# A change to a kernel

A Trainium2 kernel in raw Bass for eight cores. Each change is traced through the code before it is run; then its result is given, and at the end why.

## The inputs

From the reference program:

~~~python
kernel_name = 'mk_seq_postln_d1_jaxref_1024_c0ec82'
~~~

The reference program's inputs, by name, type and shape, before any split over the cores:

~~~text
L0_attn_resid: float32 [8, 4096, 1024]
L0_attn_W_Q: float32 [1024, 16, 64]
L0_attn_W_K: float32 [1024, 8, 64]
L0_attn_W_V: float32 [1024, 8, 64]
L0_attn_W_out: float32 [64, 16, 1024]
L0_attn_b_out: float32 [1024]
L0_ffn_wqkv: float32 [2, 1024, 1536]
L0_ffn_q_scale: float32 [2, 64]
L0_ffn_k_scale: float32 [2, 64]
L0_ffn_wo: float32 [2, 512, 1024]
L0_ffn_ln_g: float32 [2, 1024]
L0_ffn_ln_b: float32 [2, 1024]
L0_ffn_w1: float32 [2, 1024, 5460]
L0_ffn_b1: float32 [2, 5460]
L0_ffn_w2: float32 [2, 2730, 1024]
L0_ffn_b2: float32 [2, 1024]
~~~

## The kernel

This version passes the check below. Parts that the changes do not touch are left out, as marked.

~~~python
import numpy as np
import ml_dtypes
from contextlib import ExitStack
import concourse.bass as bass
import concourse.mybir as mybir
from concourse.bass_utils import run_bass_kernel_spmd
F32 = mybir.dt.float32
BF16 = mybir.dt.bfloat16
AF = mybir.ActivationFunctionType
ALU = mybir.AluOpType
T = 4096
D = 1024
NC = 8
QB = 512
NQB = T // QB
EPS = 1e-5
XW = 4160
XO = 64
# ... lines 19 to 32 left out
        return [(4 * b + 1, 128, 384, 128, 128), (4 * b + 3, 384, 128, 0, 0)]
    return [(4 * b + 2, 256, 256, 256, 256)]
def p1_first_col(b, s):
    return 256 if s == 4 * b + 2 else 0
def p1_plan():
    steps, start = [], []
    for b in range(NQB):
        start.append(len(steps))
# ... lines 41 to 75 stand in the diff
    sems = []
    def sem(n):
        sems.append(nc.alloc_semaphore(name="p1_" + n))
        return sems[-1]
    wq_s = en(nc.sbuf_tensor("a_wq", [128, NC, D], BF16))
    wk_s = en(nc.sbuf_tensor("a_wk", [128, NC, 512], BF16))
    wv_s = en(nc.sbuf_tensor("a_wv", [128, NC, 512], BF16))
    wo_s = en(nc.sbuf_tensor("a_wo", [128, NC, D], BF16))
    bo_s = en(nc.sbuf_tensor("a_bo", [128, D], F32))
    kt = en(nc.sbuf_tensor("a_kt", [128, 4, T], BF16))
    vt = en(nc.sbuf_tensor("a_vt", [128, T // 128, 4, 192], BF16))
    qt = en(nc.sbuf_tensor("a_qt", [128, 8, 512], BF16))
# ... lines 88 to 98 stand in the diff
    ps_s = [en(nc.psum_tensor(f"a_pss{i}", [128, 2, 512], F32)) for i in range(2)]
    ps_z = [en(nc.psum_tensor(f"a_psz{i}", [128, 512], F32)) for i in range(2)]
    ps_f = [en(nc.psum_tensor(f"a_psf{i}", [128, 512], F32)) for i in range(2)]
    w_in = [sem(f"w_in{i}") for i in range(4)]
    bo_in = sem("bo_in")
    x_in = [sem(f"x_in{i}") for i in range(2)]
    xr_in = [sem(f"xr_in{i}") for i in range(4)]
    x1_out = [sem(f"x1_out{i}") for i in range(4)]
    xt_out = sem("xt_out")
# ... lines 108 to 112 left out
    z_copied = sem("z_copied")
    den_ln = sem("den_ln")
    den_inv = sem("den_inv")
    zt_done = sem("zt_done")
    f_done = sem("f_done")
    f_free = sem("f_free")
    y_var = sem("y_var")
    y_ln = sem("y_ln")
    y_rstd = sem("y_rstd")
# ... lines 122 to 130 stand in the diff
    for g, (b, p, s) in enumerate(steps):
# ... lines 132 to 137 stand in the diff
    for it in units:
# ... lines 139 to 152 stand in the diff
        @blk.gpsimd
        def _(g):
            def load_x(tile):
                if tile >= 2:
                    g.wait_ge(f_done, unit_done("AT", (tile - 2) // 4, (tile - 2) % 4))
                g.dma_start(xin[:, tile % 2, :], dr["resid"][tile * 128:(tile + 1) * 128, :]
                            ).then_inc(x_in[tile % 2], 16)
            def add_bias(b, i):
# ... lines 161 to 164 left out
            g.dma_start(wk_s[:, :, :], dr["wk"]).then_inc(w_in[0], 16)
# ... lines 166 to 168 left out
            g.dma_start(wv_s[:, :, :], dr["wv"]).then_inc(w_in[1], 16)
            for c in range(0, NC, 2):
                g.dma_start(wq_s[:, c:c + 2, :], dr["wq"][:, c:c + 2, :]).then_inc(w_in[2], 16)
            load_x(4)
            load_x(5)
            for c in range(0, NC, 2):
                g.dma_start(wo_s[:, c:c + 2, :], dr["wo"][:, c:c + 2, :]).then_inc(w_in[3], 16)
            g.wait_ge(bo_in, 16)
            for b in range(NQB + 1):
                if b >= 1:
                    for i in range(4):
                        add_bias(b - 1, i)
                for tile in range(4 * b + 6, min(4 * b + 10, 4 * NQB)):
                    load_x(tile)
        @blk.sync
        def _(sy):
            sy.dma_start(bo_s[:, :], dr["bout"]).then_inc(bo_in, 16)
            for i in range(4):
                sy.dma_start(y[:, i, :], dr["resid"][i * 128:(i + 1) * 128, :]
                             ).then_inc(xr_in[i], 16)
            for b in range(1, NQB + 1):
                for i in range(4):
                    t0 = (4 * (b - 1) + i) * 128
                    sy.wait_ge(y_norm, 4 * (b - 1) + i + 1)
                    sy.dma_start(dr["x1"][1 + t0:1 + t0 + 128, :], y[:, i, :]
                                 ).then_inc(x1_out[i], 16)
                for i in range(4):
                    if b < NQB:
                        t0 = (4 * b + i) * 128
                        sy.wait_ge(x1_out[i], 16 * b)
                        sy.wait_ge(yb_set, 4 * (b - 1) + i + 1)
                        sy.dma_start(y[:, i, :], dr["resid"][t0:t0 + 128, :]
                                     ).then_inc(xr_in[i], 16)
                for h in range(2):
                    t0 = (b - 1) * 512 + h * 256
                    sy.wait_ge(f_free, unit_done("CT", b - 1, 2 * h + 1))
                    sy.dma_start(dr["xT1"][:, XO + t0:XO + t0 + 256]
                                 .rearrange("(c p) j -> p c j", p=128), xs[:, :, :]
                                 ).then_inc(xt_out, 16)
            for i in range(4):
                sy.wait_ge(x1_out[i], 16 * NQB)
            sy.wait_ge(xt_out, 32 * NQB)
        @blk.tensor
        def _(t):
# ... lines 213 to 222 stand in the diff
                    for c in range(NC):
                        inst = t.transpose(out[:, :].bitcast(BF16)[:, c * 128:(c + 1) * 128],
                                           xin[:, tile % 2, c * 128:(c + 1) * 128],
                                           ident_bf[:, :])
                elif kind == "CT":
# ... lines 228 to 261 stand in the diff
                    t.wait_ge(e_done, g - 1)
                if s == 0:
                    t.wait_ge(f_free, unit_done("Q", b, p))
                    if p == 0:
                        t.wait_ge(f_free, unit_done("K", b, 3))
                parts = p1_step_parts(b, s)
                masked = [q for q in parts if q[4] is not None]
                for n, (k, q0, w, c0, _m) in enumerate(parts):
                    for h in range(2):
                        inst = t.matmul(ps_s[g % 2][:, h, c0:c0 + w],
# ... lines 272 to 274 left out
                for n, (_k, _q, _w, _c, m) in enumerate(masked):
                    for h in range(2):
                        inst = t.matmul(ps_s[g % 2][:, h, m:m + 128], ident_bf[:, :], mk[:, :],
                                        start=False, stop=(n == len(masked) - 1),
                                        skip_group_check=True)
                inst.then_inc(s_done, 1)
            def values(g):
                b, p, s = steps[g]
                pi = 8 * b + p
                t.wait_ge(e_done, g + 1)
                if s == 0:
# ... lines 286 to 292 stand in the diff
                        inst = t.matmul(ps_z[h][:, q0:q0 + w],
                                        vt[:, k, p // 2, h * 64:h * 64 + 128],
                                        pt[:, g % 4, h, c0:c0 + w],
                                        start=(s == 0 and n == 0),
                                        stop=(s == n_st(b) - 1), skip_group_check=True)
                inst.then_inc(pv_done, 1)
            for u in first_units:
                unit(*u)
# ... lines 301 to 318 stand in the diff
                s.wait_ge(y_var, n + 1)
                s.activation(mv[:, i, 2:3], mv[:, i, 2:3], AF.Ln).then_inc(y_ln, 1)
                s.wait_ge(y_ln, n + 1)
                s.activation(mv[:, i, 3:4], mv[:, i, 2:3], AF.Exp, scale=-0.5
                             ).then_inc(y_rstd, 1)
            for it in range(last_it + 4):
                if it < NG:
                    b, p, si = steps[it]
# ... lines 327 to 332 left out
                for pi in range(8 * NQB):
                    if pair_last[pi] + 3 == it:
                        den(pi)
                for (b, i), at in w_tile_it.items():
                    if at + 1 == it:
                        rstd(b, i)
        @blk.vector
        def _(v):
            own = Count(v_own)
            def unit_out(kind, b, i):
                n = unit_no[kind, b, i]
                src = ps_f[n % 2]
                v.wait_ge(f_done, n + 1)
                if kind == "AT":
                    if i == 0 and b >= 1:
                        v.wait_ge(f_done, unit_done("Q", b - 1, 7))
                    v.tensor_copy(xT[:, :, i * 128:(i + 1) * 128],
                                  src[:, :].bitcast(BF16).rearrange("p (c j) -> p c j", c=NC)
                                  ).then_inc(f_free, 1)
                elif kind == "CT":
                    half = 2 * b + i // 2
                    if i % 2 == 0 and half >= 1:
                        v.wait_ge(xt_out, 16 * half)
                    v.tensor_copy(xs[:, :, (i % 2) * 128:(i % 2) * 128 + 128],
                                  src[:, :].bitcast(BF16).rearrange("p (c j) -> p c j", c=NC)
                                  ).then_inc(f_free, 1)
                elif kind == "K":
                    v.tensor_copy(kt[:, i, b * 512:(b + 1) * 512], src[:, :]).then_inc(f_free, 1)
                elif kind == "V":
# ... lines 362 to 365 left out
                    ).then_inc(f_free, 1)
                elif kind == "Q":
                    if b >= 1:
                        v.wait_ge(s_done, pair_last[8 * (b - 1) + i] + 1)
                    v.tensor_copy(qt[:, i, :], src[:, :]).then_inc(f_free, 1)
                else:
                    tile, h = i // 2, i % 2
                    v.wait_ge(res_set, 4 * b + tile + 1)
                    v.tensor_tensor(y[:, tile, h * 512:(h + 1) * 512], src[:, :],
                                    y[:, tile, h * 512:(h + 1) * 512], ALU.add
                                    ).then_inc(f_free, 1)
                    v.wait_ge(f_free, n + 1)
                    v.bn_stats(st[:, tile, h * 6:h * 6 + 6], y[:, tile, h * 512:(h + 1) * 512]
                               ).then_inc(v_own, 1)
                    own.val += 1
                    if h == 1:
                        v.wait_ge(v_own, own.val)
                        v.bn_aggr(mv[:, tile, 0:2], st[:, tile, :]).then_inc(v_own, 1)
                        own.val += 1
                        v.wait_ge(v_own, own.val)
# ... lines 386 to 419 stand in the diff
                for pi in range(8 * NQB):
                    if pair_last[pi] + 2 == it:
                        z_copy(pi)
                for (b, i), at in w_tile_it.items():
                    if at + 3 == it:
                        normalize(b, i)
    ctx.close()
# ... lines 427 to 442 left out
def p2_plan():
    steps, start = [], []
    for tb in range(NQB):
        start.append(len(steps))
        for p in range(4):
            for s in range(5 if tb else 3):
                steps.append((tb, p, s))
    start.append(len(steps))
    units = {}
    def new_block(tb):
        return ([("QK", tb, m) for m in range(8)] + [("V", tb, i) for i in range(4)]
                + [("SS", tb, 0)] + [("IB", tb, m) for m in (0, 4, 1, 5, 2, 6, 3, 7)])
    for tb in range(NQB):
        qk = [("QK", tb + 1, m) for m in range(8)] if tb + 1 < NQB else []
        rest = new_block(tb + 1)[8:] if tb + 1 < NQB else []
        wo = [("W", tb - 1, i) for i in range(8)] if tb else []
        if rest and wo:
            order = (qk + [rest[0], wo[0], rest[1], wo[1], rest[4], rest[2], wo[2], rest[3], wo[3]]
                     + [rest[5], wo[4], rest[6], wo[5], rest[7], wo[6], rest[8], wo[7]] + rest[9:])
        elif rest:
            order = qk + rest[:2] + [rest[4]] + rest[2:4] + rest[5:]
        else:
            order = wo
        weight = {"QK": 8, "V": 8, "SS": 8, "IB": 1, "W": 4}
        total = sum(weight[u[0]] for u in order)
        first = 5 if not rest else 0
        n, run = start[tb + 1] - start[tb] - first, 0
        for u in order:
            units.setdefault(start[tb] + first + (run * n) // total, []).append(u)
            run += weight[u[0]]
    for i in range(8):
        units.setdefault(start[NQB] + 5 + i // 2, []).append(("W", NQB - 1, i))
    return steps, start, units, new_block(0)
def p2_inner_attention(nc, dr, layer, x_in_d, xT_d, x_out_d, ident_bf, mk_i):
    ctx = ExitStack()
    en = ctx.enter_context
    L = str(layer)
    sems = []
    def sem(n):
        sems.append(nc.alloc_semaphore(name=f"p2{L}_{n}"))
        return sems[-1]
    sb = lambda n, shape, dt: en(nc.sbuf_tensor(f"b{L}_{n}", shape, dt))
# ... lines 485 to 489 left out
    xs = sb("xs", [128, 2, NC, 512], BF16)
# ... lines 491 to 501 left out
    zc = sb("zc", [128, 2, 512], F32)
    rd = sb("rd", [128, 512], F32)
    zt = sb("zt", [128, 2, 4, 512], BF16)
    xr = sb("xr", [128, 4, D], F32)
    ps_s = [en(nc.psum_tensor(f"b{L}_pss{i}", [128, 2, 512], F32)) for i in range(2)]
    ps_z = [en(nc.psum_tensor(f"b{L}_psz{i}", [128, 512], F32)) for i in range(2)]
# ... lines 508 to 522 left out
    f_done = sem("f_done")
# ... lines 524 to 532 left out
    z_copied = sem("z_copied")
    den_ln = sem("den_ln")
    den_inv = sem("den_inv")
    zt_done = sem("zt_done")
    steps, start, units, first_units = p2_plan()
    NG = len(steps)
    last_it = max(max(units), NG + 4)
    n_st = lambda tb: 5 if tb else 3
    pair_last = [start[tb] + (p + 1) * n_st(tb) - 1 for tb in range(NQB) for p in range(4)]
    pv_at = {}
    for g, (tb, p, s) in enumerate(steps):
        pv_at.setdefault(g + 2, []).append(g)
    order = first_units + [u for it in sorted(units) for u in units[it]]
    unit_no = {u: i for i, u in enumerate(order)}
    qk_count = {u: i + 1 for i, u in enumerate(u for u in order if u[0] == "QK")}
    out_count = {u: i + 1 for i, u in enumerate(u for u in order if u[0] != "QK")}
    def out_of(kind, tb, i):
        return out_count[kind, tb, i]
    def unit_done(kind, tb, i):
        return unit_no[kind, tb, i] + 1
    with nc.Block() as blk:
        @blk.gpsimd
        def _(g):
            def fold(tb):
                g.wait_ge(tab_in[tb % 2], 16 * (tb // 2 + 1))
                for i in range(4):
                    g.tensor_scalar(tabs[:, tb % 2, i, :], tabs[:, tb % 2, i, :], sc[:, i:i + 1],
                                    None, ALU.mult).then_inc(tab_set, 1)
            def rotate(tb, m):
# ... lines 562 to 565 left out
                g.tensor_tensor(sh[:, n % 2, :], sh[:, n % 2, :], tabs[:, tb % 2, side + 1, :],
                                ALU.mult).then_inc(sh_sin, 1)
# ... lines 568 to 581 left out
            for tb in range(NQB):
# ... lines 583 to 586 left out
        def _(sy):
            def load_x(tb):
                if tb >= 2:
                    sy.wait_ge(f_done, max(unit_done("V", tb - 2, 3), unit_done("QK", tb - 2, 7)))
                c0 = XO + tb * 512
                sy.dma_start(xs[:, tb % 2, 0:4, :],
                             xT_d[0:512, c0:c0 + 512].rearrange("(c p) j -> p c j", p=128)
                             ).then_inc(x_in[tb % 2], 16)
                sy.dma_start(xs[:, tb % 2, 4:8, :],
                             xT_d[512:1024, c0 - 1:c0 + 511]
# ... lines 597 to 602 left out
            def load_res(tb, i):
                t0 = 1 + (4 * tb + i) * 128
                if tb >= 1:
                    sy.wait_ge(x_out[i], 16 * tb)
                sy.dma_start(xr[:, i, :], x_in_d[t0:t0 + 128, :]).then_inc(xr_in[i], 16)
# ... lines 608 to 616 left out
            for tb in range(NQB):
                if tb >= 1:
                    for i in range(4):
                        t0 = 1 + (4 * (tb - 1) + i) * 128
                        sy.wait_ge(f_out, out_of("W", tb - 1, 2 * i + 1))
                        sy.dma_start(x_out_d[t0:t0 + 128, :], xr[:, i, :]).then_inc(x_out[i], 16)
                if tb + 2 < NQB:
# ... lines 624 to 628 left out
            for i in range(4):
                t0 = 1 + (4 * (NQB - 1) + i) * 128
                sy.wait_ge(f_out, out_of("W", NQB - 1, 2 * i + 1))
                sy.dma_start(x_out_d[t0:t0 + 128, :], xr[:, i, :]).then_inc(x_out[i], 16)
            for i in range(4):
                sy.wait_ge(x_out[i], 16 * NQB)
        @blk.tensor
        def _(t):
            def unit(kind, tb, i):
                n = unit_no[kind, tb, i]
                out = ps_f[n % 2]
                if n >= 2:
                    before = order[n - 2]
                    if before[0] == "QK":
                        t.wait_ge(qf_set, qk_count[before])
                    else:
                        t.wait_ge(f_out, out_count[before])
                if kind in ("QK", "V"):
                    t.wait_ge(x_in[tb % 2], 32 * (tb // 2 + 1))
                if kind == "QK":
                    t.wait_ge(wq_in, 64)
                    for c in range(NC):
                        inst = t.matmul(out[:, :], w_s[:, c, i * 128:(i + 1) * 128],
                                        xs[:, tb % 2, c, :], start=(c == 0), stop=(c == NC - 1))
                elif kind == "V":
                    t.wait_ge(wv_in, 32)
                    for c in range(NC):
                        inst = t.matmul(out[:, :], xs[:, tb % 2, c, i * 128:(i + 1) * 128],
                                        w_s[:, c, 1024:1536], start=(c == 0), stop=(c == NC - 1))
                elif kind == "SS":
                    t.wait_ge(con_in, 48)
                    for m in range(8):
                        t.wait_ge(sq_set, 8 * tb + m + 1)
                        inst = t.matmul(out[:, :], sel[:, m, :], sq[:, m, :],
                                        start=(m == 0), stop=(m == 7))
                elif kind == "IB":
                    t.wait_ge(inv_zero, 1)
                    t.wait_ge(inv_set, tb + 1)
                    inst = t.matmul(out[:, :], selb[:, i, :], inv[:, :], start=True, stop=True)
                else:
                    t.wait_ge(wo_in, 32)
                    t.wait_ge(zt_done, 8 * (tb + 1))
                    tile, h = i // 2, i % 2
                    for c in range(4):
                        inst = t.matmul(out[:, :], zt[:, tb % 2, c, tile * 128:(tile + 1) * 128],
                                        wo_s[:, c, h * 512:(h + 1) * 512],
                                        start=(c == 0), stop=(c == 3))
                inst.then_inc(f_done, 1)
            def key_tile(tb, k):
                return (tb * 4 + k - 4) % 12
            def scores(g):
                tb, p, s = steps[g]
# ... lines 681 to 684 left out
                parts = p2_step_parts(tb, s)
                for n, (k, q0, w, _m, _a) in enumerate(parts):
                    slot, c0 = key_tile(tb, k), p2_column(tb, s, n, q0)
                    for h in range(2):
                        t.matmul(ps_s[g % 2][:, h, c0:c0 + w],
# ... lines 690 to 693 left out
                for n, (_k, q0, _w, m, a) in enumerate(parts):
                    for h in range(2):
                        inst = t.matmul(ps_s[g % 2][:, h, m:m + 128], ident_bf[:, :], mk_i[:, a, :],
                                        start=False, stop=(n == len(parts) - 1),
                                        skip_group_check=True)
                inst.then_inc(s_done, 1)
            def values(g):
                tb, p, s = steps[g]
                pi = 4 * tb + p
                t.wait_ge(e_done, g + 1)
                if s == 0:
                    t.wait_ge(ones_set, 1)
                    t.wait_ge(f_out, out_of("V", tb, 3))
                    if pi >= 1:
                        t.wait_ge(z_copied, 2 * pi)
                for n, (k, q0, w, _m, _a) in enumerate(p2_step_parts(tb, s)):
                    c0 = p2_column(tb, s, n, q0)
                    for h in range(2):
                        inst = t.matmul(ps_z[h][:, q0:q0 + w],
                                        vt[:, key_tile(tb, k), p, h * 64:h * 64 + 128],
                                        pt[:, g % 4, h, c0:c0 + w], start=(s == 0 and n == 0),
                                        stop=(s == n_st(tb) - 1), skip_group_check=True)
                inst.then_inc(pv_done, 1)
            for u in first_units:
                unit(*u)
            for it in range(last_it + 1):
                if it < NG:
                    scores(it)
                for u in units.get(it, []):
                    unit(*u)
                for g in pv_at.get(it, []):
                    values(g)
        @blk.scalar
        def _(s):
            def take_qk(tb, m):
                n = 8 * tb + m
                u = ("QK", tb, m)
                s.wait_ge(f_done, unit_no[u] + 1)
# ... lines 732 to 738 left out
                if tb >= 1:
                    s.wait_ge(f_done, unit_done("SS", tb - 1, 0))
                s.activation(sq[:, m, :], qf[:, n % 4, :], AF.Square).then_inc(sq_set, 1)
            def norm(tb):
                s.wait_ge(f_out, out_of("SS", tb, 0))
                s.activation(ssr[:, :], ssr[:, :], AF.Ln).then_inc(ss_ln, 1)
                s.wait_ge(ss_ln, tb + 1)
                s.wait_ge(inv_zero, 1)
                if tb >= 1:
                    s.wait_ge(f_done, unit_done("IB", tb - 1, 7))
                s.activation(inv[0:16, :], ssr[:, :], AF.Exp, scale=-0.5).then_inc(inv_set, 1)
            def den(pi):
                s.wait_ge(z_copied, 2 * (pi + 1))
                if pi >= 1:
                    s.wait_ge(zt_done, 2 * pi)
                s.activation(rd[0:64, :], zc[64:128, 0, :], AF.Ln).then_inc(den_ln, 1)
                s.activation(rd[64:128, :], zc[0:64, 1, :], AF.Ln).then_inc(den_ln, 1)
                s.wait_ge(den_ln, 2 * (pi + 1))
                s.activation(rd[:, :], rd[:, :], AF.Exp, scale=-1.0).then_inc(den_inv, 1)
            for kind, tb, i in first_units:
                if kind == "QK":
                    take_qk(tb, i)
                elif kind == "SS":
                    norm(tb)
            for it in range(last_it + 4):
                if it < NG:
                    tb, p, si = steps[it]
# ... lines 766 to 771 left out
                for kind, tb, i in units.get(it - 1, []):
# ... lines 773 to 781 left out
        def _(v):
            def unit_out(kind, tb, i):
                n = unit_no[kind, tb, i]
                src = ps_f[n % 2]
                if kind == "QK":
# ... lines 787 to 791 left out
                    v.tensor_tensor(t1[:, i, :], qf[:, k % 4, :], tabs[:, tb % 2, 2 * (i // 4), :],
                                    ALU.mult).then_inc(t1_set, 1)
# ... lines 794 to 798 left out
                v.wait_ge(f_done, n + 1)
# ... lines 800 to 812 left out
                elif kind == "IB":
# ... lines 814 to 817 left out
                    v.tensor_tensor(dest, src[:, :], t1[:, i, :], ALU.mult).then_inc(f_out, 1)
# ... lines 819 to 824 left out
            def z_copy(pi):
                v.wait_ge(pv_done, pair_last[pi] + 1)
                if pi >= 1:
                    v.wait_ge(zt_done, 2 * pi)
                for h in range(2):
                    v.tensor_copy(zc[:, h, :], ps_z[h][:, :]).then_inc(z_copied, 1)
            def z_scale(pi):
                tb, p = pi // 4, pi % 4
                v.wait_ge(den_inv, pi + 1)
                if tb >= 2:
                    v.wait_ge(f_done, unit_done("W", tb - 2, 7))
                v.tensor_tensor(zt[0:64, tb % 2, p, :], zc[0:64, 0, :], rd[0:64, :], ALU.mult
                                ).then_inc(zt_done, 1)
                v.tensor_tensor(zt[64:128, tb % 2, p, :], zc[64:128, 1, :], rd[64:128, :], ALU.mult
                                ).then_inc(zt_done, 1)
# ... lines 840 to 857 left out
NW = 12
# ... lines 859 to 870 left out
def p3_inner_ffn(nc, dr, layer, x_in_d, x_out_d, xT_out_d, x1_d, out_d, ident_bf):
    ctx = ExitStack()
    en = ctx.enter_context
    L = str(layer)
    final = out_d is not None
    sems = []
    def sem(n):
        sems.append(nc.alloc_semaphore(name=f"p3{L}_{n}"))
        return sems[-1]
    sb = lambda n, shape, dt: en(nc.sbuf_tensor(f"c{L}_{n}", shape, dt))
# ... lines 881 to 897 left out
    else:
        yb = sb("yb", [128, 2, D], BF16)
        xs = sb("xs", [128, 2, NC, 128], BF16)
    ps = [en(nc.psum_tensor(f"c{L}_ps{i}", [128, 512], F32)) for i in range(6)]
    ps_t = [en(nc.psum_tensor(f"c{L}_pst{i}", [128, 512], F32)) for i in range(2)]
# ... lines 903 to 919 left out
    if final:
# ... lines 921 to 926 left out
        y_norm = sem("y_norm")
    else:
        yb_set = sem("yb_set")
        xt_out = [sem(f"xt_out{i}") for i in range(2)]
# ... lines 931 to 945 left out
    def unit_done(*u):
        return unit_no[u] + 1
    with nc.Block() as blk:
        @blk.gpsimd
        def _(g):
            def load_w1(n):
                q, j, a = n // (2 * NJ), (n % (2 * NJ)) // 2, n % 2
                if n >= NW:
                    old = n - NW
                    g.wait_ge(m_done, unit_done("ga"[old % 2], old // (2 * NJ),
# ... lines 956 to 987 left out
        def _(sy):
# ... lines 989 to 996 left out
            def load_y(n):
                if n >= NY:
                    sy.wait_ge(y_out[n % NY], 16 * (n // NY))
                if n >= NY and not final:
                    sy.wait_ge(yb_set, n - NY + 1)
# ... lines 1002 to 1008 left out
            def store_y(n):
                if final:
                    sy.wait_ge(y_norm, n + 1)
# ... lines 1012 to 1017 left out
            def store_xT(n):
                sy.wait_ge(tr_out, tr_no["x", n // NT, n % NT] + 1)
                sy.dma_start(xT_out_d[:, XO + n * 128:XO + (n + 1) * 128]
                             .rearrange("(c p) j -> p c j", p=128), xs[:, n % 2, :, :]
                             ).then_inc(xt_out[n % 2], 16)
# ... lines 1023 to 1031 left out
            for q in range(NB):
# ... lines 1033 to 1035 left out
                for i in range(NT):
# ... lines 1037 to 1041 left out
                    if not final and i >= 2:
                        store_xT(n - 2)
                    store_y(n)
                if not final:
                    store_xT(q * NT + NT - 2)
                    store_xT(q * NT + NT - 1)
            for i in range(NY):
                sy.wait_ge(y_out[i], 16 * (NB * NT // NY))
            if not final:
                for i in range(2):
                    sy.wait_ge(xt_out[i], 16 * (NB * NT // 2))
        @blk.tensor
        def _(t):
# ... lines 1055 to 1061 left out
            def up(kind, q, j, h):
# ... lines 1063 to 1067 left out
                for c in range(NC):
                    inst = t.matmul(ps[n % 6][:, :], w1_s[:, w % NW, c, :],
                                    hn[:, c, h * 512:(h + 1) * 512],
                                    start=(c == 0), stop=(c == NC - 1))
                inst.then_inc(m_done, 1)
            def down(q, i, h):
# ... lines 1074 to 1076 left out
                for j in range(NJ):
                    if i == 0 and h == 0:
                        t.wait_ge(m_out, out_count["a", q, j, 1])
                    inst = t.matmul(ps[n % 6][:, :], h2[:, j, i * 128:(i + 1) * 128],
                                    w2_s[:, j, h * 512:(h + 1) * 512],
                                    start=(j == 0), stop=(j == NJ - 1))
                inst.then_inc(m_done, 1)
            def turn(kind, q, i):
                n = tr_no[kind, q, i]
                src = hb if kind == "h" else yb
                if kind == "h":
                    t.wait_ge(hb_set, q * NT + i + 1)
                else:
                    t.wait_ge(yb_set, q * NT + i + 1)
                if n >= 2:
                    t.wait_ge(tr_out, n - 1)
                for c in range(NC):
                    inst = t.transpose(ps_t[n % 2][:, :].bitcast(BF16)[:, c * 128:(c + 1) * 128],
                                       src[:, i % 2, c * 128:(c + 1) * 128], ident_bf[:, :])
                inst.then_inc(tr_done, 1)
# ... lines 1097 to 1113 left out
        def _(s):
            def rstd(n):
                s.wait_ge(h_var, n + 1)
                s.activation(hmv[:, n % 2, 2:3], hmv[:, n % 2, 2:3], AF.Ln).then_inc(h_ln, 1)
# ... lines 1118 to 1120 left out
            def turned(kind, q, i):
# ... lines 1122 to 1124 left out
                if kind == "h":
                    s.wait_ge(con_in, 48)
                    if q >= 1:
                        s.wait_ge(m_done, unit_done("a", q - 1, NJ - 1, 1))
                    for c in range(NC):
                        inst = s.activation(hn[:, c, i * 128:(i + 1) * 128],
                                            src[:, c * 128:(c + 1) * 128], AF.Identity,
                                            scale=gb[:, 0, c:c + 1], bias=gb[:, 1, c:c + 1])
                else:
                    m = q * NT + i
                    if m >= 2:
                        s.wait_ge(xt_out[m % 2], 16 * (m // 2))
                    inst = s.activation(xs[:, m % 2, :, :],
                                        src.rearrange("p (c j) -> p c j", c=NC), AF.Identity)
                inst.then_inc(tr_out, 1)
# ... lines 1140 to 1147 left out
            def out_rstd(n):
                s.wait_ge(y_var, n + 1)
                s.activation(ymv[:, n % 2, 2:3], ymv[:, n % 2, 2:3], AF.Ln).then_inc(y_ln, 1)
# ... lines 1151 to 1174 left out
        def _(v):
# ... lines 1176 to 1191 left out
            def h_norm(n):
# ... lines 1193 to 1195 left out
                v.tensor_scalar(hb[:, n % 2, :], h_s[:, n % NH, :], hmv[:, n % 2, 0:1],
                                hmv[:, n % 2, 3:4], ALU.subtract, ALU.mult).then_inc(hb_set, 1)
            def gate(q, j, h):
# ... lines 1199 to 1201 left out
                if q >= 1 and j == 0:
                    v.wait_ge(m_done, unit_done("y", q - 1, NT - 1, 1))
                v.scalar_tensor_tensor(h2[:, j, h * 512:(h + 1) * 512], ps[unit_no[u] % 6][:, :],
                                       b1c[:, 0, j:j + 1], glu[:, (g_count["g", q, j, h] - 1) % 4, :],
                                       ALU.add, ALU.mult).then_inc(m_out, 1)
            def residual(q, i, h):
# ... lines 1208 to 1214 left out
                if final:
                    if n >= 2 and h == 0:
                        v.wait_ge(y_norm, n - 1)
# ... lines 1218 to 1227 left out
            def out_norm(n):
                v.wait_ge(y_rstd, n + 1)
                v.tensor_scalar(y[:, n % NY, :], y[:, n % NY, :], ymv[:, n % 2, 0:1],
                                ymv[:, n % 2, 3:4], ALU.subtract, ALU.mult).then_inc(y_norm, 1)
            def to_bf(n):
                if n >= 2:
                    v.wait_ge(tr_done, tr_no["x", (n - 2) // NT, (n - 2) % NT] + 1)
                v.tensor_copy(yb[:, n % 2, :], y[:, n % NY, :]).then_inc(yb_set, 1)
# ... lines 1236 to 1262 left out
def STAGE_IN():
    made = {"p1": ("x1", "xT1"), "p20": ("x2",), "p30": ("x3", "xT3"), "p21": ("x4",)}
    return {t: t.replace("T", "") for s, ts in made.items() if s not in STAGES for t in ts}
def build_program():
    nc = bass.Bass("TRN2", target_bir_lowering=False)
    def given(name, shape, dt=F32):
        return nc.dram_tensor(name, shape, dt, kind="ExternalInput").ap()
# ... lines 1270 to 1278 left out
        return nc.dram_tensor(name, shape, dt, kind=kind).ap()
    dr = {}
# ... lines 1281 to 1288 left out
    dr["x1"] = between("x1", [T + 1, D], F32, "p1", "p20", "p31")
    dr["xT1"] = between("xT1", [D, XW], BF16, "p1", "p20")
# ... lines 1291 to 1298 left out
    la = [dict(dr, wqkv=given(f"wqkv{l}", [128, NC, 1536]), wo_i=given(f"wo_i{l}", [128, 4, D]),
               sc=given(f"sc{l}", [128, 4]), w1=given(f"w1_{l}", [2 * NJ, 128, NC, 128]),
               w2=given(f"w2_{l}", [128, NJ, D]), b1=given(f"b1_{l}", [128, 2, NJ]),
               gb=given(f"gb{l}", [128, 2, NC]), b2=given(f"b2_{l}", [128, D]))
          for l in range(2)]
    out = between("out", [T, D], F32, "p31", "p61")
    with ExitStack() as ctx:
        en = ctx.enter_context
# ... lines 1307 to 1338 stand in the diff
            p1_outer_attention(nc, dr, ident_bf, mk_do)
        if "p20" in STAGES:
            p2_inner_attention(nc, la[0], 0, dr["x1"], dr["xT1"], dr["x2"], ident_bf, mk_i)
        if "p30" in STAGES:
            p3_inner_ffn(nc, la[0], 0, dr["x2"], dr["x3"], dr["xT3"], None, None, ident_bf)
        if "p21" in STAGES:
            p2_inner_attention(nc, la[1], 1, dr["x3"], dr["xT3"], dr["x4"], ident_bf, mk_i)
        if "p31" in STAGES:
            p3_inner_ffn(nc, la[1], 1, dr["x4"], None, None, dr["x1"], out, ident_bf)
# ... lines 1348 to 1420 left out
~~~

## The check

Each version is built for the chip and then run in the instruction-level simulator with its race detector on. The run must end, and the outputs must be finite and agree with the reference within bounds. A version can fail by a data race, a semaphore race, a deadlock, NaN or inf, wrong values, a read of memory that it has not written, or a refusal by the build. The simulator fills memory that was never written with NaN and refuses most reads of bytes that still belong to an earlier tile.

## Change 1, to the kernel above

~~~diff
--- before.py
+++ after.py
@@ -41,35 +41,45 @@
         for p in range(8):
             for s in range(4 * b + 3):
                 steps.append((b, p, s))
-    n_it = len(steps)
-    start.append(n_it)
-    units = {}
-    def put(it, unit):
-        units.setdefault(it, []).append(unit)
-    for b in range(NQB + 1):
-        i0 = start[b]
-        n = 4 * b + 3 if b < NQB else 4
-        if 1 <= b < NQB:
-            put(i0, ("Q", b, 7))
-        if b >= 1:
-            for i in range(8):
-                put(i0 + 6 + (i * max(n, 8)) // 8 if b < NQB else i0 + 6 + i // 2, ("W", b - 1, i))
-        if b + 1 < NQB:
-            for i in range(4):
-                put(i0 + n - 1 if b else i0, ("AT", b + 1, i))
-            rest = [("K", b + 1, i) for i in range(4)] + [("V", b + 1, i) for i in range(4)]
-            if b >= 1:
-                rest = rest[:2] + [("CT", b - 1, i) for i in range(4)] + rest[2:]
-            first = n if b else 1
-            span = 8 * n - first
-            for i, unit in enumerate(rest):
-                put(i0 + first + (i * span) // len(rest), unit)
-            for p in range(7):
-                put(i0 + (p + 1) * n, ("Q", b + 1, p))
-        elif b >= 1:
-            for i in range(4):
-                put(i0 + n + i * n if b < NQB else i0 + 14 + i, ("CT", b - 1, i))
-    return steps, start, units
+    start.append(len(steps))
+    parts = {}
+    def put(it, unit, c0=0, c1=NC):
+        parts.setdefault(it, []).append((unit, c0, c1))
+    def spread(its, group):
+        pieces = []
+        for u in group:
+            n = 1 if u[0] in ("AT", "CT") else NC
+            pieces += [(u, c) for c in range(n)]
+        for i, (u, c) in enumerate(pieces):
+            it = its[(i * len(its)) // len(pieces)]
+            if u[0] in ("AT", "CT"):
+                put(it, u)
+            elif it in parts and parts[it][-1][0] == u and parts[it][-1][2] == c:
+                parts[it][-1] = (u, parts[it][-1][1], c + 1)
+            else:
+                put(it, u, c, c + 1)
+    for b in range(NQB):
+        nxt, bef = b + 1 < NQB, b >= 1
+        n = 4 * b + 3
+        K = [("K", b + 1, i) for i in range(4)] if nxt else []
+        V = [("V", b + 1, i) for i in range(4)] if nxt else []
+        AT = [("AT", b + 1, i) for i in range(4)] if nxt else []
+        W = [("W", b - 1, i) for i in range(8)] if bef else []
+        CT = [("CT", b - 1, i) for i in range(4)] if bef else []
+        groups = [AT + K[0:2], W[0:2], W[2:4] + CT[0:1], W[4:6] + CT[1:2], W[6:8] + CT[2:3],
+                  K[2:4] + CT[3:4], V[0:2], V[2:4]]
+        for p in range(8):
+            i0 = start[b] + p * n + 2
+            if p == 0 and bef:
+                put(i0, ("Q", b, 7))
+            elif p >= 1 and nxt:
+                put(i0, ("Q", b + 1, p - 1))
+            spread(range(i0 + 1, i0 + n) if n > 3 else range(i0, i0 + n), groups[p])
+    for i in range(8):
+        put(start[NQB] + 6 + i // 2, ("W", NQB - 1, i))
+    for i in range(4):
+        put(start[NQB] + 14 + i, ("CT", NQB - 1, i))
+    return steps, start, parts
 def p1_outer_attention(nc, dr, ident_bf, mk):
     ctx = ExitStack()
     en = ctx.enter_context
@@ -88,11 +98,11 @@
     xT = en(nc.sbuf_tensor("a_xT", [128, NC, 512], BF16))
     xin = en(nc.sbuf_tensor("a_xin", [128, 2, D], BF16))
     pt = en(nc.sbuf_tensor("a_pt", [128, 4, 2, 512], BF16))
-    zc = en(nc.sbuf_tensor("a_zc", [128, 512], F32))
+    zc = en(nc.sbuf_tensor("a_zc", [128, 2, 512], F32))
     rd = en(nc.sbuf_tensor("a_rd", [128, 512], F32))
-    zt = en(nc.sbuf_tensor("a_zt", [128, 8, 512], BF16))
+    zt = en(nc.sbuf_tensor("a_zt", [128, 2, 8, 512], BF16))
     y = en(nc.sbuf_tensor("a_y", [128, 4, D], F32))
-    yb = en(nc.sbuf_tensor("a_yb", [128, 4, D], BF16))
+    yb = en(nc.sbuf_tensor("a_yb", [128, 2, D], BF16))
     xs = en(nc.sbuf_tensor("a_xs", [128, NC, 256], BF16))
     st = en(nc.sbuf_tensor("a_st", [128, 4, 12], F32))
     mv = en(nc.sbuf_tensor("a_mv", [128, 4, 4], F32))
@@ -122,9 +132,9 @@
     y_norm = sem("y_norm")
     yb_set = sem("yb_set")
     v_own = sem("v_own")
-    steps, start, units = p1_plan()
+    steps, start, parts = p1_plan()
     NG = len(steps)
-    last_it = max(max(units), NG + 4)
+    last_it = max(max(parts), NG + 4)
     n_st = lambda b: 4 * b + 3
     pair_last = [start[b] + (p + 1) * n_st(b) - 1 for b in range(NQB) for p in range(8)]
     pv_at = {}
@@ -132,6 +142,7 @@
         pv_at.setdefault(g + (3 if s == 0 else 2), []).append(g)
     first_units = ([("AT", 0, i) for i in range(4)] + [("K", 0, i) for i in range(4)]
                    + [("V", 0, i) for i in range(4)] + [("Q", 0, i) for i in range(8)])
+    units = {it: [u for u, _c0, c1 in parts[it] if c1 == NC] for it in sorted(parts)}
     order = first_units + [u for it in sorted(units) for u in units[it]]
     unit_no = {u: i for i, u in enumerate(order)}
     w_tile_it = {}
@@ -139,14 +150,6 @@
         for kind, b, i in units[it]:
             if kind == "W" and i % 2 == 1:
                 w_tile_it[b, i // 2] = it
-    z_scale_it = []
-    for pi in range(8 * NQB):
-        at = pair_last[pi] + 5
-        if pi % 8 == 0 and pi:
-            at = max(at, w_tile_it[pi // 8 - 1, 3] + 1)
-        if pi + 1 < 8 * NQB:
-            at = min(at, pair_last[pi + 1] + 2)
-        z_scale_it.append(at)
     def unit_done(kind, b, i):
         return unit_no[kind, b, i] + 1
     with nc.Block() as blk:
@@ -213,10 +216,11 @@
             def wait_bank(n):
                 if n >= 2:
                     t.wait_ge(f_free, n - 1)
-            def unit(kind, b, i):
+            def unit(kind, b, i, c0=0, c1=NC):
                 n = unit_no[kind, b, i]
                 out = ps_f[n % 2]
-                wait_bank(n)
+                if c0 == 0:
+                    wait_bank(n)
                 if kind == "AT":
                     tile = 4 * b + i
                     t.wait_ge(x_in[tile % 2], 16 * (tile // 2 + 1))
@@ -228,34 +232,39 @@
                     t.wait_ge(yb_set, 4 * b + i + 1)
                     for c in range(NC):
                         inst = t.transpose(out[:, :].bitcast(BF16)[:, c * 128:(c + 1) * 128],
-                                           yb[:, i, c * 128:(c + 1) * 128], ident_bf[:, :])
+                                           yb[:, i % 2, c * 128:(c + 1) * 128], ident_bf[:, :])
                 elif kind == "K":
-                    t.wait_ge(w_in[0], 16)
-                    t.wait_ge(f_free, unit_done("AT", b, 3))
-                    for c in range(NC):
+                    if c0 == 0:
+                        t.wait_ge(w_in[0], 16)
+                        t.wait_ge(f_free, unit_done("AT", b, 3))
+                    for c in range(c0, c1):
                         inst = t.matmul(out[:, :], wk_s[:, c, i * 128:(i + 1) * 128], xT[:, c, :],
                                         start=(c == 0), stop=(c == NC - 1))
                 elif kind == "V":
-                    t.wait_ge(w_in[1], 16)
-                    t.wait_ge(f_free, unit_done("AT", b, 3))
-                    for c in range(NC):
+                    if c0 == 0:
+                        t.wait_ge(w_in[1], 16)
+                        t.wait_ge(f_free, unit_done("AT", b, 3))
+                    for c in range(c0, c1):
                         inst = t.matmul(out[:, :], xT[:, c, i * 128:(i + 1) * 128], wv_s[:, c, :],
                                         start=(c == 0), stop=(c == NC - 1))
                 elif kind == "Q":
-                    t.wait_ge(w_in[2], 64)
-                    t.wait_ge(f_free, unit_done("AT", b, 3))
-                    for c in range(NC):
+                    if c0 == 0:
+                        t.wait_ge(w_in[2], 64)
+                        t.wait_ge(f_free, unit_done("AT", b, 3))
+                    for c in range(c0, c1):
                         inst = t.matmul(out[:, :], wq_s[:, c, i * 128:(i + 1) * 128], xT[:, c, :],
                                         start=(c == 0), stop=(c == NC - 1))
                 else:
-                    t.wait_ge(w_in[3], 64)
-                    t.wait_ge(zt_done, 8 * (b + 1))
+                    if c0 == 0:
+                        t.wait_ge(w_in[3], 64)
+                        t.wait_ge(zt_done, 16 * (b + 1))
                     tile, h = i // 2, i % 2
-                    for c in range(NC):
-                        inst = t.matmul(out[:, :], zt[:, c, tile * 128:(tile + 1) * 128],
+                    for c in range(c0, c1):
+                        inst = t.matmul(out[:, :], zt[:, b % 2, c, tile * 128:(tile + 1) * 128],
                                         wo_s[:, c, h * 512:(h + 1) * 512],
                                         start=(c == 0), stop=(c == NC - 1))
-                inst.then_inc(f_done, 1)
+                if c1 == NC:
+                    inst.then_inc(f_done, 1)
             def scores(g):
                 b, p, s = steps[g]
                 if g >= 2:
@@ -286,7 +295,7 @@
                     t.wait_ge(ones_set, 1)
                     t.wait_ge(f_free, unit_done("V", b, 3))
                     if pi >= 1:
-                        t.wait_ge(z_copied, 4 * pi)
+                        t.wait_ge(z_copied, 2 * pi)
                 parts = p1_step_parts(b, s)
                 for n, (k, q0, w, c0, _m) in enumerate(parts):
                     for h in range(2):
@@ -301,18 +310,19 @@
             for it in range(last_it + 1):
                 if it < NG:
                     scores(it)
-                for u in units.get(it, []):
-                    unit(*u)
+                for u, c0, c1 in parts.get(it, []):
+                    unit(*u, c0, c1)
                 for g in pv_at.get(it, []):
                     values(g)
         @blk.scalar
         def _(s):
             def den(pi):
-                s.wait_ge(z_copied, 4 * (pi + 1))
+                s.wait_ge(z_copied, 2 * (pi + 1))
                 if pi >= 1:
-                    s.wait_ge(zt_done, pi)
-                s.activation(rd[:, :], rd[:, :], AF.Ln).then_inc(den_ln, 1)
-                s.wait_ge(den_ln, pi + 1)
+                    s.wait_ge(zt_done, 2 * pi)
+                s.activation(rd[0:64, :], zc[64:128, 0, :], AF.Ln).then_inc(den_ln, 1)
+                s.activation(rd[64:128, :], zc[0:64, 1, :], AF.Ln).then_inc(den_ln, 1)
+                s.wait_ge(den_ln, 2 * (pi + 1))
                 s.activation(rd[:, :], rd[:, :], AF.Exp, scale=-1.0).then_inc(den_inv, 1)
             def rstd(b, i):
                 n = 4 * b + i
@@ -386,34 +396,34 @@
                         v.tensor_scalar(mv[:, tile, 2:3], mv[:, tile, 1:2], EPS, None, ALU.add
                                         ).then_inc(y_var, 1)
             def z_copy(pi):
-                b = pi // 8
                 v.wait_ge(pv_done, pair_last[pi] + 1)
                 if pi >= 1:
-                    v.wait_ge(zt_done, pi)
-                v.tensor_copy(zc[0:64, :], ps_z[0][0:64, :]).then_inc(z_copied, 1)
-                v.tensor_copy(rd[0:64, :], ps_z[0][64:128, :]).then_inc(z_copied, 1)
-                v.tensor_copy(rd[64:128, :], ps_z[1][0:64, :]).then_inc(z_copied, 1)
-                v.tensor_copy(zc[64:128, :], ps_z[1][64:128, :]).then_inc(z_copied, 1)
+                    v.wait_ge(zt_done, 2 * pi)
+                for h in range(2):
+                    v.tensor_copy(zc[:, h, :], ps_z[h][:, :]).then_inc(z_copied, 1)
             def z_scale(pi):
                 b, p = pi // 8, pi % 8
                 v.wait_ge(den_inv, pi + 1)
-                if p == 0 and b >= 1:
-                    v.wait_ge(f_done, unit_done("W", b - 1, 7))
-                v.tensor_tensor(zt[:, p, :], zc[:, :], rd[:, :], ALU.mult).then_inc(zt_done, 1)
+                if b >= 2:
+                    v.wait_ge(f_done, unit_done("W", b - 2, 7))
+                v.tensor_tensor(zt[0:64, b % 2, p, :], zc[0:64, 0, :], rd[0:64, :], ALU.mult
+                                ).then_inc(zt_done, 1)
+                v.tensor_tensor(zt[64:128, b % 2, p, :], zc[64:128, 1, :], rd[64:128, :], ALU.mult
+                                ).then_inc(zt_done, 1)
             def normalize(b, i):
                 n = 4 * b + i
                 v.wait_ge(y_rstd, n + 1)
                 v.tensor_scalar(y[:, i, :], y[:, i, :], mv[:, i, 0:1], mv[:, i, 3:4],
                                 ALU.subtract, ALU.mult).then_inc(y_norm, 1)
                 v.wait_ge(y_norm, n + 1)
-                if b >= 1:
-                    v.wait_ge(f_done, unit_done("CT", b - 1, i))
-                v.tensor_copy(yb[:, i, :], y[:, i, :]).then_inc(yb_set, 1)
+                if n >= 2:
+                    v.wait_ge(f_done, unit_done("CT", (n - 2) // 4, (n - 2) % 4))
+                v.tensor_copy(yb[:, i % 2, :], y[:, i, :]).then_inc(yb_set, 1)
             for u in first_units:
                 unit_out(*u)
             for it in range(last_it + 6):
                 for pi in range(8 * NQB):
-                    if z_scale_it[pi] == it:
+                    if min(pair_last[pi] + 5, (pair_last + [1 << 30])[pi + 1] + 2) == it:
                         z_scale(pi)
                 for u in units.get(it, []):
                     unit_out(*u)
@@ -1307,32 +1317,32 @@
         ident_bf = en(nc.sbuf_tensor("ident_bf", [128, 128], BF16))
         mk_do = en(nc.sbuf_tensor("mk_do", [128, 128], BF16))
         mk_i = en(nc.sbuf_tensor("mk_i", [128, 2, 128], BF16))
-        zrow = en(nc.sbuf_tensor("zrow", [1, D], F32))
-        zcol = en(nc.sbuf_tensor("zcol", [128, NC, XO], BF16))
+        zcol = en(nc.sbuf_tensor("zcol", [128, XO], BF16))
         boot = en(nc.semaphore("boot"))
         row_out = en(nc.semaphore("row_out"))
         zero_set = en(nc.semaphore("zero_set"))
         with nc.Block() as blk:
             @blk.vector
             def _(v):
-                v.memset(zrow[:, :], 0.0).then_inc(zero_set, 1)
-                v.memset(zcol[:, :, :], 0.0).then_inc(zero_set, 1)
+                v.memset(zcol[:, :], 0.0).then_inc(zero_set, 1)
             @blk.sync
             def _(sy):
                 sy.dma_start(ident_bf[:, :], dr["ident"]).then_inc(boot, 16)
                 sy.dma_start(mk_do[:, :], dr["mask_do"]).then_inc(boot, 16)
                 sy.dma_start(mk_i[:, :, :], dr["mask_i"]).then_inc(boot, 16)
-                sy.wait_ge(zero_set, 2)
+                sy.wait_ge(zero_set, 1)
                 n_out = 0
                 for x, made in ((dr["x2"], "p20"), (dr["x4"], "p21")):
                     if made in STAGES:
-                        sy.dma_start(x[0:1, :], zrow[:, :]).then_inc(row_out, 16)
+                        sy.dma_start(x[0:1, :].rearrange("a (p j) -> (a p) j", p=32),
+                                     zcol[0:32, :].bitcast(F32)).then_inc(row_out, 16)
                         n_out += 16
                 for xT, made in ((dr["xT1"], "p1"), (dr["xT3"], "p30")):
                     if made in STAGES:
-                        sy.dma_start(xT[:, 0:XO].rearrange("(c p) j -> p c j", p=128),
-                                     zcol[:, :, :]).then_inc(row_out, 16)
-                        n_out += 16
+                        for c in range(NC):
+                            sy.dma_start(xT[c * 128:(c + 1) * 128, 0:XO], zcol[:, :]
+                                         ).then_inc(row_out, 16)
+                            n_out += 16
                 sy.wait_ge(boot, 48)
                 sy.wait_ge(row_out, n_out)
         if "p1" in STAGES:
~~~

### Trace

1. Hunks in order.
- `p1_plan`: units are cut into per-`c` pieces and spread over groups; CT(b-1) tiles now sit next to the W units.
- Buffers: `zc` [128,2,512], `zt` two slots, `yb` four slots to two.
- `units` is rebuilt from `parts`; `z_scale_it` is removed.
- PE `unit`: takes `c0,c1`; waits only at `c0 == 0`, `f_done` only at `c1 == NC`; W waits `zt_done` 16 per block; CT reads `yb[:, i % 2]`.
- `z_copied` 2 per pair, `zt_done` 2 per pair, `den_ln` 2 per pair.
- `normalize` waits for CT of tile n-2.
- Boot: `zrow` removed, `zcol` [128,64], `zero_set` 1, more row DMAs.

2. Space. Does phase 1 still fit? Bytes per partition: weights 49152, `bo` 4096, `kt` 32768, `vt` 49152, `qt` 8192, `xT` 8192, `xin` 4096, `pt` 8192, `zc` 4096, `rd` 2048, `zt` 16384, `y` 16384, `yb` 4096, `xs` 4096, `st` 192, `mv` 64: 211200. The shared `ident_bf` 256, `mk_do` 256, `mk_i` 512 and `zcol` 128 bring it to 212352. The Trainium skill gives 224 KiB less 16 KiB of DMA scratch, 212992. It fits by a few hundred bytes.

3. Pieces. Can another unit start in the same `ps_f` bank between two pieces of one unit? For b=1, n=7, start[1]=24. Group p covers its i0+1..i0+6 with i0=24+7p+2, and Q alone is at i0. Each group ends before the next i0, and pieces run in list order. Units are therefore contiguous in PE order, and numbering by last piece equals that order. For n=3 the range begins at i0, but Q is put there first and is whole. Closed by `put(i0, ...)` preceding `spread`.

4. First use of new data. K(b+1,2..3) end in p=5 and V(b+1,3) ends by start[b+1]+1 (25 for b=0). `values` at s=0 is called at g+3 = start[b+1]+3, and waits `unit_done("V", b, 3)`. Q(b,7) at start[b]+2 precedes AT at start[b]+3, and AT's copy waits for `unit_done("Q", b - 1, 7)` before overwriting `xT`. Both are in order.

5. Softmax denominator. `z_copy` now makes two full copies and both PE and `den` wait `2 * pi` and `2 * (pi + 1)`. `den` reads `zc[64:128, 0]` into `rd[0:64]` and `zc[0:64, 1]` into `rd[64:128]`; then Exp waits `den_ln` at 2(pi+1). It overwrites `rd` only after `zt_done` 2·pi. `z_scale` waits `den_inv`, and its two SBUF inputs start in the same quadrant (0 and 0, 64 and 64). W(0) waits `zt_done` 16 = 8 pairs × 2; z_scale(7) is at 23+5=28, while W(0,0) is at 34. Slot reuse is guarded by W(b-2,7). Nothing fails here.

6. Boot. `zcol[0:32, :].bitcast(F32)` is 32×32 fp32 = 1024 = D, matching the row viewed with p=32. `zero_set` has one increment and one wait of 1. Eight DMAs per xT each add 16 to `n_out`. Consistent.

7. `yb` with two slots. normalize(b,2) waits for CT(b,0) on PE. For block 0's output (placed in b=1): W(0,0..1) are in p=1, its 34..39, so `w_tile_it[0,0]`=39 and normalize(0,0) runs at vector it=42. CT(0,0) is in p=2: i0=40, its 41..46, piece 16 of 17, 16·6//17=5, it=46. Tile 1 ends also at 46, so normalize(0,1) is at 49. Tile 2 ends in p=3 (its 48..53) at 53, normalize at 56, after CT(0,0) at 46. CT(0,1) at 53 needs `yb_set` 2, given at 49. This part advances.

8. CT's vector side uses `xs`. The printed lines are `if i % 2 == 0 and half >= 1: v.wait_ge(xt_out, 16 * half)` with `half = 2 * b + i // 2`. For CT(0,0) half=0, no wait. For CT(0,2) half=1, so the vector engine waits `xt_out` ≥ 16. Where is that increment, and what precedes it?

9. It is the sync queue's h=0 xT store at b=1. Before it, in program order, sync executes `sy.wait_ge(y_norm, 4 * (b - 1) + i + 1)` for i=0..3, hence `y_norm` ≥ 4, and then `sy.wait_ge(yb_set, 4 * (b - 1) + i + 1)` up to 4. So the store cannot issue before normalize(0,3) has run on the vector engine.

10. Where does normalize(0,3) stand? Group p=4 is `W[6:8] + CT[2:3]`: i0=24+28+2=54, its 55..60, 17 pieces. The last piece of W(0,7) has index 15: 15·6//17=5, it=60. CT(0,2) has index 16: 96//17=5, it=60. So `w_tile_it[0,3]`=60, and normalize(0,3) is called at `at + 3` = 63. The vector queue calls `unit_out` for CT(0,2) at it=60, three iterations earlier.

11. Does the vector engine really reach that wait? CT(0,2) on PE needs `yb_set` 3, supplied by normalize(0,2) at 56, and its bank; `f_done` follows. Vector passes `f_done` and then stops at `xt_out` ≥ 16. Sync is stopped at `y_norm` ≥ 4. `y_norm` 4 lies behind the stopped vector instruction on an in-order queue. The only printed `xt_out` increments in phase 1 are those stores. The cycle closes irrespective of timing.

12. Was it open before the change? Old W(0,7) was at i0+6+6=i0+12 (n=7), with normalize at i0+15. Old CT(0,2) was rest index 4: i0+7+4·49//10=i0+26. The normalization of all four tiles came first, so the stores could issue. The new grouping puts CT(0,2) ahead of normalize(0,3). The final block keeps the safe order: normalize(7,3) at +12, CT(7,2) at +16.

13. Ranking. Arithmetic, counts and space hold in the places checked. The cycle vector → `xt_out` → sync → `y_norm` → vector in block 1 is certain on every schedule, and no earlier fault was found. The forecast is a deadlock.

Verdict before the run: it deadlocks (chance of passing: 4 in 100).

### Result

The version deadlocked.

~~~text
DeadlockException: Deadlock detected!
simulate(): machine quiescent with 5 timeline(s) still parked — deadlock:
  Core 0: SP waits for DVE, DVE waits for SP.
  Core 0: SP is stuck at I-240 (EventSemaphore, just before kernel.py:196): p1_y_norm (Sem133) is 3 and must be >= 4. DVE I-14787 (TensorScalarPtr, kernel.py:416) would add 1, but comes 13 instructions after I-14774, where DVE is stuck; 28 more instructions would add to it.
  Core 0: DVE is stuck at I-14774 (EventSemaphore, just before kernel.py:366): p1_xt_out (Sem118) is 0 and must be >= 16. SP I-255 (DMACopy, kernel.py:208) would add 16, but comes 15 instructions after I-240, where SP is stuck; 15 more instructions would add to it.
  Core 0: PL is stuck at I-135 (EventSemaphore, just before kernel.py:165): p1_xr_in0 (Sem110) is 16 and must be >= 32. SP I-244 (DMACopy, kernel.py:203) would add 16, but comes 4 instructions after I-240, where SP is stuck; 6 more instructions would add to it.
  Core 0: ACT is stuck at I-10995 (EventSemaphore, just before kernel.py:323): p1_z_copied (Sem124) is 24 and must be >= 26. DVE I-14778 (TensorCopy, kernel.py:403) would add 1, but comes 4 instructions after I-14774, where DVE is stuck; 103 more instructions would add to it.
  Core 0: PE is stuck at I-1660 (EventSemaphore, just before kernel.py:241): p1_f_free (Sem129) is 60 and must be >= 61. DVE I-14775 (TensorCopy, kernel.py:366) would add 1, but comes 1 instruction after I-14774, where DVE is stuck; 195 more instructions would add to it.
~~~

## Trying a fix

Steps 8 to 11 found this fault: `p1_y_norm` 3 of 4 holds SP, and `p1_xt_out` 0 of 16 holds DVE, set off by `W[6:8] + CT[2:3]`. Every `CT(b-1,2)` must follow `normalize(b-1,3)` on DVE; group 5 would be too early in block 7.

~~~diff
--- before.py
+++ after.py
@@ -67,6 +67,6 @@
         W = [("W", b - 1, i) for i in range(8)] if bef else []
         CT = [("CT", b - 1, i) for i in range(4)] if bef else []
-        groups = [AT + K[0:2], W[0:2], W[2:4] + CT[0:1], W[4:6] + CT[1:2], W[6:8] + CT[2:3],
-                  K[2:4] + CT[3:4], V[0:2], V[2:4]]
+        groups = [AT + K[0:2], W[0:2], W[2:4] + CT[0:1], W[4:6] + CT[1:2], W[6:8],
+                  K[2:4], V[0:2] + CT[2:4], V[2:4]]
         for p in range(8):
             i0 = start[b] + p * n + 2
~~~

In block 1, `normalize(0,3)` runs at 63 and `CT(0,2)`, `CT(0,3)` at 74. In block 7, where K and V are empty, `normalize(6,3)` falls one iteration into group 5, and group 6 starts after it. The other CT tiles and the last block keep their order. Pieces stay contiguous and no buffer grows, so the few hundred spare bytes remain. The residual risk is a fault behind this early deadlock, in later blocks or phases. Chance of passing: 87 in 100.

The patched version passed the check.

The pass confirms that block 1's cycle is gone and that the check finds no further fault in a later block or phase; nothing was run on a chip. The patch cures the fault. "Every `CT(b-1,2)` must follow" holds only while SP keeps its order, with the h=0 store behind the wait for `y_norm` 4. The patch gives up the planned places of `CT[2:4]` beside `W[6:8]` and `K[2:4]`. The printed code shows another place to mend: the h=0 store needs only `CT(b-1,1)`, which does not need `normalize(b-1,3)`, so SP could issue that store before its wait for `normalize(b-1,3)`.

## Why change 1 failed

The rule is from the code: an in-order queue stopped at a wait cannot reach an increment that stands behind that wait. Before the change, the old plan put normalize(0,3) ahead of CT(0,2) on the vector queue. The Trainium skill calls VectorE strict FIFO and lists unsatisfiable semaphore waits as a cause of hangs, so a chip would hang too (not run).

The trace in hindsight. Steps 8 to 11 decided it, and the message shows the same cycle.

Step 12 is false in three numbers. "Old W(0,7) was at i0+6+6=i0+12" is i0+13, since `max(n, 8)` is 8 and 7·8//8 is 7. "normalize at i0+15" is i0+16. "i0+7+4·49//10=i0+26" is i0+23, since `rest` held 12 units: 4·49//12 is 16. The old order still stands, 16 before 23.

The trace named no second fault. The patched version's pass leaves its space and count checks uncontradicted.

To carry over. When a change reschedules units on one in-order queue, re-check each wait there against the other queue's program order: list every wait that precedes the awaited increment, and see whether any needs, directly or through further queues, a later instruction of the waiting queue.
